# A change to a kernel

A Trainium2 kernel in Tile. Each change is traced through the code before it is run; then its result is given, and at the end why.

## The kernel

This version passes the check below. Parts that the changes do not touch are left out, as marked.

~~~python
from contextlib import ExitStack
import concourse.bass as bass
import concourse.tile as tile
from concourse import bass_isa, mybir
from concourse.bass import ts
from concourse.masks import make_identity
from concourse._compat import with_exitstack
F32 = mybir.dt.float32
BF = mybir.dt.bfloat16
I32 = mybir.dt.int32
AF = mybir.ActivationFunctionType
ALU = mybir.AluOpType
AX = mybir.AxisListType
PSUM = bass.MemoryType.PSUM
# ... lines 15 to 18 left out
def performer_moe_kernel(
# ... lines 20 to 30 left out
    cols: bass.AP,
# ... lines 32 to 36 left out
):
    nc = tc.nc
    P = 128
    T, D = x_in.shape
    NB, NT = 8, 4
    NC = T // P
    TB = NT * P
    KD = D // P
    H, DH, M = 16, 16, 64
    HC = H // KD
    FF = w1.shape[1]
    NF = FF // P
    E = gw.shape[1]
    CAP = T // E
    NJ = CAP // P
    XG = D + E + 1
    NORM = DH ** -0.25
    RATIO = M ** -0.5
    EPS_K = 1e-4
    LN_EPS = 1e-5
    const = ctx.enter_context(tc.tile_pool(name="const", bufs=1))
# ... lines 58 to 72 stand in the diff
    nc.gpsimd.iota(mod_i, pattern=[[-1, P]], base=P, channel_multiplier=1)
    nc.vector.tensor_scalar(mod_i, mod_i, E - 1, None, ALU.bitwise_and)
    same = sp.tile([P, P], BF, name="same")
    nc.vector.tensor_scalar(same, mod_i, 0.0, None, ALU.is_equal)
    before = sp.tile([P, P], BF, name="before")
    nc.gpsimd.affine_select(
        out=before, in_=same, compare_op=ALU.is_gt, fill=0.0,
        base=0, pattern=[[1, P]], channel_multiplier=-1,
    )
    ones_w = sp.tile([P, 2 * P], BF, name="ones_w")
    nc.gpsimd.memset(ones_w, 1.0)
    one_c = sp.tile([P, 1], F32, name="one_c")
    nc.gpsimd.memset(one_c, 1.0)
    pcol = sp.tile([P, 1], F32, name="pcol")
    nc.gpsimd.iota(
        pcol, pattern=[[0, 1]], base=0, channel_multiplier=1,
        allow_small_or_imprecise_dtypes=True,
    )
    ccol = sp.tile([P, NC, NJ], BF, name="ccol")
    nc.gpsimd.iota(
# ... lines 93 to 98 stand in the diff
        allow_small_or_imprecise_dtypes=True,
    )
    def row(i):
        return rows_sb[:, i, :]
    def row_n(i, n):
        return rows_sb[:, i : i + 1, :].to_broadcast([P, n, D])
    def ln_stats(src, n, tag):
        st = small.tile([P, n, 6], F32, tag="st", name=f"st_{tag}")
# ... lines 107 to 113 stand in the diff
        return mv, rs
    def plain(dst, src, mv, rs, i):
        nc.vector.tensor_scalar(
            dst, src, mv[:, i, 0:1], rs[:, i : i + 1], ALU.subtract, ALU.mult
        )
    def affine(dst, src, mv, rs, i, gi, bi):
        nc.vector.scalar_tensor_tensor(
            dst, src, mv[:, i, 0:1], row(gi), ALU.subtract, ALU.mult
# ... lines 122 to 127 stand in the diff
        for i in range(n):
            plain(dst[:, i, :], src[:, i, :], mv, rs, i)
        return mv, rs
    def ln_affine(dst, src, n, gi, bi, tag):
        mv, rs = ln_stats(src, n, tag)
        for i in range(n):
            affine(dst[:, i, :], src[:, i, :], mv, rs, i, gi, bi)
    def transposed(pool, dst, src, tag):
        for c in range(KD):
            pt = pool.tile([P, TB], F32, tag="mm", name=f"pt_{tag}_{c}")
            for t in range(NT):
                nc.tensor.transpose(pt[:, ts(t, P)], src[:, t, ts(c, P)], ident)
            nc.scalar.copy(dst[:, c, :], pt)
    with ExitStack() as attn:
        ps_px = attn.enter_context(tc.tile_pool(name="ps_px", bufs=2, space=PSUM))
        ps_mm = attn.enter_context(tc.tile_pool(name="ps_mm", bufs=3, space=PSUM))
        ps_sm = attn.enter_context(tc.tile_pool(name="ps_sm", bufs=1, space=PSUM))
        wp = attn.enter_context(tc.tile_pool(name="w", bufs=1))
# ... lines 146 to 151 stand in the diff
                x0, x_in[b * TB : (b + 1) * TB, :].rearrange("(t p) d -> p t d", p=P)
            )
            x0s[b] = x0
        wq_sb = wp.tile([P, KD, D], F32, name="wq_sb")
        wk_sb = wp.tile([P, KD, D], F32, name="wk_sb")
        wv_sb = wp.tile([P, KD, D], F32, name="wv_sb")
        wo_sb = wp.tile([P, KD, D], F32, name="wo_sb")
        w1_sb = wp.tile([P, KD, FF], F32, name="w1_sb")
        w2_sb = wp.tile([P, NF, D], F32, name="w2_sb")
        gw_sb = wp.tile([P, KD, E], F32, name="gw_sb")
        pj = wp.tile([P, HC, M], F32, name="pj")
        nc.gpsimd.memset(pj, 0.0)
        nc.sync.dma_start(wk_sb, wk.rearrange("(c p) o -> p c o", p=P))
        nc.sync.dma_start(wq_sb, wq.rearrange("(c p) o -> p c o", p=P))
        nc.scalar.dma_start(cols_sb, cols)
        for h in range(HC):
            nc.scalar.dma_start(pj[h * DH : (h + 1) * DH, h, :], projT)
        nc.vector.tensor_scalar(pj, pj, NORM, None, ALU.mult)
        nc.sync.dma_start(wv_sb, wv.rearrange("(c p) o -> p c o", p=P))
# ... lines 171 to 178 left out
        hsel = wp.tile([P, HC], F32, name="hsel")
        nc.gpsimd.memset(hsel, 0.5 * NORM * NORM)
        nc.gpsimd.affine_select(
            out=hsel, in_=hsel, compare_op=ALU.is_ge, fill=0.0,
            base=0, pattern=[[-DH, HC]], channel_multiplier=1,
        )
        nc.gpsimd.affine_select(
            out=hsel, in_=hsel, compare_op=ALU.is_ge, fill=0.0,
            base=DH - 1, pattern=[[DH, HC]], channel_multiplier=-1,
        )
        v_augs, ctxs = [], []
        for i in range(2):
            va = wp.tile([P, NT, H, DH + 1], F32, name=f"v_aug{i}")
            nc.gpsimd.memset(va, 1.0)
            v_augs.append(va)
            cb = wp.tile([P, H // 2, 2, DH + 1], F32, name=f"ctxb{i}")
            nc.gpsimd.memset(cb, 0.0)
            ctxs.append(cb)
        def project(b, xnT, w_sb, col, tag):
            qT = a1.tile([P, KD, TB], F32, tag=f"{tag}T", name=f"{tag}T_{b}")
            sq = a1.tile([P, KD, TB], F32, tag="sq", name=f"sq{tag}_{b}")
            for c in range(KD):
                pq = ps_mm.tile([P, TB], F32, tag="mm", name=f"p{tag}_{b}_{c}")
                for kc in range(KD):
                    nc.tensor.matmul(
                        pq, w_sb[:, kc, ts(c, P)], xnT[:, kc, :],
                        start=(kc == 0), stop=(kc == KD - 1),
                    )
                nc.vector.tensor_scalar(
                    qT[:, c, :], pq, cols_sb[:, col + c : col + c + 1], None, ALU.add
                )
                nc.scalar.activation(sq[:, c, :], qT[:, c, :], AF.Square)
            pd = ps_sm.tile([P, NT, H], F32, tag="sm", name=f"pd{tag}_{b}")
            for t in range(NT):
                for c in range(KD):
                    nc.tensor.matmul(
                        pd[:, t, c * HC : (c + 1) * HC], sq[:, c, ts(t, P)], hsel,
                        start=True, stop=True,
                    )
            diag = small.tile([P, NT, H], F32, tag=f"diag{tag}", name=f"diag{tag}_{b}", bufs=2)
# ... lines 219 to 225 left out
        def raw_features(qT, t, tag):
            pxs = ps_px.tile([P, 2, KD, HG, M], F32, tag="px", name=tag)
            for c in range(KD):
                for g in range(2):
                    gs = slice(g * 64, (g + 1) * 64)
                    nc.tensor.matmul(
                        pxs[:, g, c, :, :].rearrange("p h m -> p (h m)"),
                        qT[gs, c, ts(t, P)],
# ... lines 234 to 237 left out
        xns, r1s, hTs = {}, {}, {}
        def normalise(b):
            load_x(b)
            xn = a2.tile([P, NT, D], F32, tag="xn", name=f"xn_{b}")
            ln_plain(xn, x0s[b], NT, f"a{b}")
            xns[b] = xn
        def attention(b):
            v_aug, ctxb = v_augs[b % 2], ctxs[b % 2]
            xn = xns.pop(b)
            xnT = a1.tile([P, KD, TB], F32, tag="xnT", name=f"xnT_{b}")
            transposed(ps_mm, xnT, xn, f"x{b}")
            nc.gpsimd.tensor_tensor(xn, xn, row_n(BO, NT), ALU.add)
# ... lines 250 to 254 left out
            kp = a1.tile([P, NT, H, M], F32, tag="kp", name=f"kp_{b}")
            mxk = small.tile([P, NT, H], F32, tag="mxk", name=f"mxk_{b}", bufs=2)
            for t in range(NT):
                pxs = raw_features(kT, t, f"pxk_{b}_{t}")
                for g in range(2):
                    nc.vector.tensor_reduce(
                        head_cols(mxk[:, t, :], g), pxs[:, g, :, :, :], AX.X, ALU.max
# ... lines 262 to 268 left out
            mxt = small.tile([P, H], F32, tag="mxt", name=f"mxt_{b}", bufs=2)
            nc.vector.tensor_reduce(mxt, mxk.rearrange("p t h -> p h t"), AX.X, ALU.max)
            mxa = small.tile([P, H], F32, tag="mxa", name=f"mxa_{b}", bufs=2)
            nc.gpsimd.partition_all_reduce(mxa, mxt, P, bass_isa.ReduceOp.max)
            nstab = small.tile([P, H], F32, tag="nstab", name=f"nstab_{b}", bufs=2)
            nc.vector.tensor_scalar(nstab, mxa, -1.0, None, ALU.mult)
            for t in range(NT):
                pv = ps_mm.tile([P, D], F32, tag="mm", name=f"pv_{b}_{t}")
                for kc in range(KD):
                    nc.tensor.matmul(
                        pv, xnT[:, kc, ts(t, P)], wv_sb[:, kc, :],
                        start=(kc == 0), stop=(kc == KD - 1),
                    )
                nc.vector.tensor_tensor(
# ... lines 283 to 285 left out
                    ALU.add,
# ... lines 287 to 289 left out
            def contexts(pairs):
                for hp in pairs:
                    for h in (2 * hp, 2 * hp + 1):
                        nc.scalar.activation(
                            kp[:, :, h, :], kp[:, :, h, :], AF.Exp, bias=nstab[:, h : h + 1]
# ... lines 295 to 308 left out
            r1 = a2.tile([P, NT, D], F32, tag="r1", name=f"r1_{b}", bufs=3)
            r1s[b] = r1
            qds, qpTs, ats = {}, {}, {}
            def features(t):
                qd = a2.tile([P, H, M], F32, tag="qd", name=f"qd_{b}_{t}")
                pxs = raw_features(qT, t, f"pxq_{b}_{t}")
                for g in range(2):
                    sh = small.tile([P, KD, HG], F32, tag="sh", name=f"sh_{b}_{t}_{g}")
                    nc.vector.tensor_reduce(sh, pxs[:, g, :, :, :], AX.X, ALU.max)
                    nc.vector.tensor_tensor(sh, sh, head_cols(diagq[:, t, :], g), ALU.add)
# ... lines 319 to 325 left out
            def turned(t):
                qd = qds.pop(t)
                qpT = a2.tile([P, H // 2, P], F32, tag="qpT", name=f"qpT_{b}_{t}")
                for g in range(2):
                    pt = ps_mm.tile([P, 4, P], F32, tag="mm", name=f"ptq_{b}_{t}_{g}")
                    for i in range(4):
                        hp = 4 * g + i
                        nc.tensor.transpose(
                            pt[:, i, :],
                            qd[:, 2 * hp : 2 * hp + 2, :].rearrange("p h m -> p (h m)"),
                            ident,
                        )
                    nc.scalar.activation(
                        qpT[:, 4 * g : 4 * g + 4, :], pt, AF.Copy,
                        bias=RATIO * EPS_K, scale=RATIO,
                    )
                qpTs[t] = qpT
            def read(t):
                qpT = qpTs.pop(t)
                po = ps_sm.tile([P, H, DH + 1], F32, tag="sm", name=f"po_{b}_{t}")
# ... lines 346 to 352 left out
                rden = small.tile([P, H], F32, tag="rden", name=f"rden_{b}_{t}")
                nc.vector.reciprocal(rden, po[:, :, DH])
                at = a2.tile([P, H, DH], F32, tag="at", name=f"at_{b}_{t}")
                nc.vector.tensor_tensor(
                    at, po[:, :, 0:DH], rden.unsqueeze(2).to_broadcast([P, H, DH]), ALU.mult
                )
                ats[t] = at
            def projected(t):
                at = ats.pop(t)
                pt = ps_mm.tile([P, KD, P], F32, tag="mm", name=f"pta_{b}_{t}")
                for c in range(KD):
                    nc.tensor.transpose(
                        pt[:, c, :],
                        at[:, c * HC : (c + 1) * HC, :].rearrange("p h d -> p (h d)"),
                        ident,
                    )
                atT = a2.tile([P, KD, P], F32, tag="atT", name=f"atT_{b}_{t}")
                nc.scalar.copy(atT, pt)
                pw = ps_mm.tile([P, D], F32, tag="mm", name=f"pw_{b}_{t}")
# ... lines 372 to 375 left out
                nc.vector.tensor_tensor(r1[:, t, :], pw, xn[:, t, :], ALU.add)
            half = H // 4
            for step in range(NT + 3):
# ... lines 379 to 384 left out
                if step == 1:
                    for g in range(2):
                        gs = slice(g * M, (g + 1) * M)
# ... lines 388 to 395 left out
                if step == 2 and b + 1 < NB:
                    normalise(b + 1)
                yield
        def mlp(b):
            r1 = r1s[b]
            ln_affine(r1, r1, NT, G2, BE2, f"b{b}")
            xaT = a1.tile([P, KD, TB], F32, tag="xaT", name=f"xaT_{b}")
            transposed(ps_mm, xaT, r1, f"a{b}")
            nc.gpsimd.tensor_tensor(r1, r1, row_n(B2, NT), ALU.add)
            yield
            hT = a1.tile([P, NF, TB], F32, tag="hT", name=f"hT_{b}")
            hTs[b] = hT
            for f in range(NF):
                ph = ps_mm.tile([P, TB], F32, tag="mm", name=f"ph_{b}_{f}")
                for c in range(KD):
                    nc.tensor.matmul(
                        ph, w1_sb[:, c, ts(f, P)], xaT[:, c, :],
                        start=(c == 0), stop=(c == KD - 1),
                    )
                nc.scalar.activation(
                    hT[:, f, :], ph, AF.Relu, bias=cols_sb[:, C_B1 + f : C_B1 + f + 1]
                )
                yield
            if b == NB - 1:
                return
            for t in range(NT):
                pw = ps_mm.tile([P, D], F32, tag="mm", name=f"pm_{b}_{t}")
                for f in range(NF):
                    nc.tensor.matmul(
                        pw, hT[:, f, ts(t, P)], w2_sb[:, f, :],
                        start=(f == 0), stop=(f == NF - 1),
                    )
                nc.vector.tensor_tensor(r1[:, t, :], pw, r1[:, t, :], ALU.add)
                yield
        def chosen_from(b, pl):
            lm = small.tile([P, NT], F32, tag="lm", name=f"lm_{b}")
            nc.vector.tensor_reduce(lm, pl, AX.X, ALU.max)
            ex = small.tile([P, NT, E], F32, tag="ex", name=f"ex_{b}")
            nc.vector.tensor_tensor(
                ex, pl, lm.unsqueeze(2).to_broadcast([P, NT, E]), ALU.subtract
            )
            nc.scalar.activation(ex, ex, AF.Exp)
            es = small.tile([P, NT], F32, tag="es", name=f"es_{b}")
            nc.vector.tensor_reduce(es, ex, AX.X, ALU.add)
            nc.vector.reciprocal(es, es)
            sb = scores[:, :, 2 * b : 2 * b + 2, :].rearrange("p k c e -> p c k e")
            nc.vector.tensor_tensor(
                sb, ex.rearrange("p (c k) e -> p c k e", k=2),
                es.rearrange("p (c k) -> p c k", k=2).unsqueeze(3).to_broadcast([P, 2, 2, E]),
                ALU.mult,
            )
            return sb
        def rescale(b, mv, rs, n, t0, sg):
            v2 = small.tile([P, n], F32, tag="v2", name=f"v2_{b}_{t0}")
            nc.gpsimd.tensor_tensor(v2, rs, rs, ALU.mult)
            nc.gpsimd.tensor_tensor(v2, v2, mv[:, :, 1], ALU.mult)
            nc.gpsimd.tensor_scalar(v2, v2, LN_EPS, None, ALU.add)
            nc.gpsimd.tensor_tensor(sg[:, t0 : t0 + n, 0], v2, mhalf[:, :n], ALU.pow)
        def store_inputs(b, xf, sg, sb):
            nc.gpsimd.tensor_copy(
                sg[:, :, 1 : 1 + E].rearrange("p (c k) e -> p c k e", k=2), sb
            )
# ... lines 458 to 470 stand in the diff
                nc.tensor.matmul(
                    pl[:, t, :], xfT[:, c, ts(t, P)], gw_sb[:, c, :],
                    start=(c == 0), stop=(c == KD - 1),
                )
# ... lines 475 to 483 stand in the diff
            xf = a1.tile([P, NT, D], F32, tag="xf", name=f"xf_{b}", bufs=2)
            sg = small.tile([P, NT, E + 1], F32, tag="sg", name=f"sg_{b}", bufs=2)
            mv, rs = ln_plain(xf, x1b, NT, f"e{b}")
            rescale(b, mv, rs, NT, 0, sg)
            store_tokens(b, xf)
            yield
            xfT = a1.tile([P, KD, TB], F32, tag="xfT", name=f"xfT_{b}")
            transposed(ps_mm, xfT, xf, f"f{b}")
            pl = ps_sm.tile([P, NT, E], F32, tag="sm", name=f"pl_{b}")
            for t in range(NT):
                logits(xfT, pl, t)
            store_inputs(b, xf, sg, chosen_from(b, pl))
# ... lines 496 to 502 stand in the diff
            pl = ps_sm.tile([P, NT, E], F32, tag="sm", name=f"pl_{b}")
            pws, lns = {}, {}
            def product(t):
                pws[t] = ps_mm.tile([P, D], F32, tag="mm", name=f"pm_{b}_{t}")
                for f in range(NF):
                    nc.tensor.matmul(
                        pws[t], hT[:, f, ts(t, P)], w2_sb[:, f, :],
                        start=(f == 0), stop=(f == NF - 1),
                    )
            def first(t):
                tt = slice(t, t + 1)
                nc.vector.tensor_tensor(r1[:, t, :], pws.pop(t), r1[:, t, :], ALU.add)
                lns["c", t] = ln_stats(r1[:, tt, :], 1, f"c{b}_{t}")
            def second(t):
                tt = slice(t, t + 1)
                mv, rs = lns.pop(("c", t))
# ... lines 519 to 532 stand in the diff
                nc.scalar.copy(xfT[:, :, ts(t, P)], pt)
                if t > 0:
                    logits(xfT, pl, t - 1)
            for t in range(NT):
                product(t)
# ... lines 538 to 549 stand in the diff
            store_x1(b, x1b)
            for t in range(NT):
                mv, rs = lns.pop(("e", t))
                rescale(b, mv, rs, 1, t, sg)
            store_inputs(b, xf, sg, sb)
        normalise(0)
        for b in range(NB + 1):
            steps = [attention(b)] if b < NB else []
            steps += [mlp(b - 1)] if 0 <= b - 1 < NB else []
            steps += [gate(b - 2)] if 0 <= b - 2 < NB else []
            while steps:
                steps = [s for s in steps if next(s, s) is not s]
        with tc.manual_schedule():
            last(NB - 1)
    order = ctx.enter_context(ExitStack())
    order.enter_context(tc.manual_schedule())
    rp = ctx.enter_context(tc.tile_pool(name="rp", bufs=1))
    ep = ctx.enter_context(tc.tile_pool(name="ep", bufs=2))
    ps_mm = ctx.enter_context(tc.tile_pool(name="ps_me", bufs=4, space=PSUM))
    ps_tr = ctx.enter_context(tc.tile_pool(name="ps_tr", bufs=2, space=PSUM))
    ps_sm = ctx.enter_context(tc.tile_pool(name="ps_se", bufs=2, space=PSUM))
    def load_expert(e):
        w1e = ep.tile([P, KD, FF], F32, tag="w1e", name=f"w1e_{e}")
        nc.sync.dma_start(w1e, f1[e].rearrange("(c p) o -> p c o", p=P))
        w2e = ep.tile([P, NF, D], F32, tag="w2e", name=f"w2e_{e}")
        nc.sync.dma_start(w2e, f2[e].rearrange("(c p) o -> p c o", p=P))
        return w1e, w2e
    W = 2 * P
    pT = ps_tr.tile([P, 2, P], F32, tag="tr", name="pT")
    for k in range(2):
        nc.tensor.transpose(
# ... lines 581 to 591 stand in the diff
        b2s_sb.rearrange("p e d -> p (e d)"),
        b2s.rearrange("e d -> (e d)").partition_broadcast(P),
    )
    hb_i = rp.tile([P, W], I32, tag="kb", name="hb_i", bufs=2)
    nc.vector.tensor_scalar(hb_i, pTf.bitcast(I32), 15, None, ALU.logical_shift_right)
    kh = rp.tile([P, W], F32, tag="kh", name="kh")
    nc.vector.tensor_copy(kh, hb_i)
    kl = rp.tile([P, W], F32, name="kl")
    khs = rp.tile([P, W], F32, tag="kb", name="khs", bufs=2)
    def low_bits():
        lb_i = rp.tile([P, W], I32, tag="kb", name="lb_i", bufs=2)
        nc.vector.tensor_scalar(lb_i, pTf.bitcast(I32), 0x7FFF, None, ALU.bitwise_and)
        yield
        nc.vector.tensor_copy(kl, lb_i)
        yield
        nc.vector.tensor_scalar(khs, kh, 32768.0, None, ALU.mult)
        yield
    def largest(keys, tag, beside):
        u = one_c
        for i in range(15):
            scale = 2.0 ** -(14 if i == 0 else 15 - i)
            junk = rp.tile([P, W], BF, tag="junk", name=f"junk_{tag}{i}")
            cnt = small.tile([P, 1], BF, tag="cnt", name=f"cnt_{tag}{i}")
            with nc.allow_low_precision(reason="whole numbers up to 256"):
                nc.vector.scalar_tensor_tensor(
                    junk, keys, scale, u.to_broadcast([P, W]), ALU.mult, ALU.is_ge,
                    accum_out=cnt,
                )
            pt = ps_sm.tile([P, 1], F32, tag="sm", name=f"ptot_{tag}{i}")
            nc.tensor.matmul(pt, same, cnt, start=True, stop=True)
            eb = small.tile([P, 1], F32, tag="eb", name=f"eb_{tag}{i}")
            nc.vector.tensor_scalar(
                eb, u, 1.0 if i == 0 else 2.0, -0.5, ALU.mult, ALU.add
            )
            next(beside, None)
            un = small.tile([P, 1], F32, tag="un", name=f"un_{tag}{i}")
            nc.vector.scalar_tensor_tensor(un, pt, CAP - 0.5, eb, ALU.is_ge, ALU.add)
# ... lines 629 to 631 left out
    hs = small.tile([P, 1], F32, tag="hs", name="hs")
    nc.vector.tensor_scalar(hs, uh, -0.5, 32768.0, ALU.add, ALU.mult)
    kc = rp.tile([P, W], F32, tag="kh", name="kc")
    nc.vector.scalar_tensor_tensor(kc, khs, hs, kl, ALU.subtract, ALU.add)
    ul = largest(kc, "l", iter(()))
    tl_ = small.tile([P, 1], F32, tag="thl", name="thl")
    nc.vector.tensor_scalar(tl_, ul, -0.5, None, ALU.add)
    above = rp.tile([P, W], BF, name="above")
    nc.vector.tensor_scalar(above, kc, tl_, None, ALU.is_gt)
    at_thr = rp.tile([P, W], BF, name="at_thr")
    nc.vector.tensor_scalar(at_thr, kc, tl_, None, ALU.is_equal)
    rk = rp.tile([P, 2, W], F32, name="rk")
    nc.vector.tensor_tensor_scan(rk[:, 0, :], ones_w, above, 0.0, ALU.mult, ALU.add)
    nc.vector.tensor_tensor_scan(rk[:, 1, :], ones_w, at_thr, 0.0, ALU.mult, ALU.add)
    cn = small.tile([P, 2], BF, tag="cn", name="cn")
    nc.vector.tensor_copy(cn, rk[:, :, W - 1])
    po = ps_sm.tile([P, 2], F32, tag="sm", name="poff")
    nc.tensor.matmul(po, before, cn, start=True, stop=False)
    nc.tensor.matmul(po[:, 1:2], same, cn[:, 0:1], start=False, stop=True)
    for i, mask in enumerate((above, at_thr)):
        nc.vector.scalar_tensor_tensor(
            rk[:, i, :], rk[:, i, :], po[:, i : i + 1], mask, ALU.add, ALU.mult
        )
    val = rp.tile([P, 2, P], F32, name="val")
    nc.vector.tensor_tensor(
        val.rearrange("p k t -> p (k t)"), rk[:, 0, :], rk[:, 1, :], ALU.add
    )
    pv = ps_tr.tile([P, 2, NC // 2, E], F32, tag="tr", name="pslot")
    for k in range(2):
        nc.tensor.transpose(
            pv[:, k, :, :].rearrange("p c e -> p (c e)"), val[:, k, :], ident
        )
    slot_i = rp.tile([P, E, NC], I32, name="slot_i")
    nc.vector.tensor_scalar(
        slot_i.rearrange("p e q -> p q e"), pv.rearrange("p k c e -> p (k c) e"),
        -1.0, None, ALU.add,
    )
    hi_i = rp.tile([P, E, NC], I32, name="hi_i")
    nc.vector.tensor_scalar(hi_i, slot_i, 7, None, ALU.arith_shift_right)
    hi = rp.tile([P, E, NC], BF, name="hi")
    nc.vector.tensor_copy(hi, hi_i)
    lo_i = rp.tile([P, E, NC], I32, name="lo_i")
    nc.vector.tensor_scalar(lo_i, slot_i, P - 1, None, ALU.bitwise_and)
    lo = rp.tile([P, E, NC], BF, name="lo")
    nc.vector.tensor_copy(lo, lo_i)
    hots, idxs = {}, {}
    def mark(e, lo_e):
        num = ep.tile([P, NC, 2, NJ], BF, tag="num", name=f"num_{e}")
        nc.vector.tensor_tensor(
            num[:, :, 0, :], hi[:, e, :].unsqueeze(2).to_broadcast([P, NC, NJ]), jcol,
            ALU.is_equal,
        )
        nc.vector.tensor_tensor(num[:, :, 1, :], num[:, :, 0, :], ccol, ALU.mult)
        nc.vector.tensor_scalar(num[:, :, 0, :], num[:, :, 0, :], pcol, None, ALU.mult)
        hot = ep.tile([P, P, NC], BF, tag="hot", name=f"hot_{e}", bufs=1)
        for h in range(2):
            q = slice(h * NC // 2, (h + 1) * NC // 2)
            nc.vector.tensor_tensor(
                hot[:, :, q], lo_e[:, q].unsqueeze(1).to_broadcast([P, P, NC // 2]),
                lane[:, :, q], ALU.is_equal,
            )
        hots[e] = hot, num
    def number(e):
        hot, num = hots.pop(e)
        pi = ps_sm.tile([P, 2, NJ], F32, tag="sm", name=f"pi_{e}")
        for q in range(NC):
            nc.tensor.matmul(
                pi.rearrange("p a j -> p (a j)"), hot[:, :, q],
                num[:, q, :, :].rearrange("p a j -> p (a j)"),
                start=(q == 0), stop=(q == NC - 1),
            )
        tl = small.tile([P, NJ], F32, tag="tl", name=f"tl_{e}")
        nc.vector.tensor_scalar(tl, pi[:, 1, :], float(P), None, ALU.mult)
        idx = rp.tile([P, NJ], I32, name=f"idx_{e}")
        nc.vector.tensor_tensor(idx, pi[:, 0, :], tl, ALU.add)
        idxs[e] = idx
    def rows_of(dst, table, idx, j):
        this = nc.gpsimd.indirect_dma_start(
            out=dst, out_offset=None, in_=table[:, :],
            in_offset=bass.IndirectOffsetOnAxis(ap=idx[:, j : j + 1], axis=0),
            bounds_check=T - 1, oob_is_err=True,
        )
        behind(table, this)
    scattered = {}
    apart = rp.tile([1, 1], F32, name="apart")
    def scatter(table, e, j, src, op=None):
        kw = {} if op is None else {"compute_op": op}
        nc.gpsimd.memset(apart, 0.0)
        this = nc.gpsimd.indirect_dma_start(
            out=table[:, :],
            out_offset=bass.IndirectOffsetOnAxis(ap=idxs[e][:, j : j + 1], axis=0),
# ... lines 723 to 792 stand in the diff
            rows_o[e] = ep.tile([P, NJ, D], F32, tag="o", name=f"o_{e}")
        o, w2e, hT, g = rows_o[e][:, j, :], ws[e][1], hTs[e], ggs[e][:, j : j + 1]
        pw = ps_mm.tile([P, D], F32, tag="mm", name=f"pwe_{e}_{j}")
        for f in range(NF):
            nc.tensor.matmul(
                pw, hT[:, f, ts(j, P)], w2e[:, f, :], start=(f == 0), stop=(f == NF - 1)
            )
# ... lines 800 to 919 stand in the diff
    from concourse.bass_utils import run_bass_kernel_spmd
    a = {k.removeprefix("L0_"): np.asarray(v) for k, v in inputs.items()}
    def by_partition(v):
        return v.reshape(-1, 128).T
    arrays = {
        "x_in": a["attn_video"].reshape(-1, 256),
        "wq": a["attn_Wq"].T,
        "wk": a["attn_Wk"].T,
        "wv": a["attn_Wv"].T,
        "wo": a["attn_Wo"].T,
        "projT": a["attn_proj"].T,
        "w1": a["attn_W1"].T,
        "w2": a["attn_W2"].T,
        "rows": np.stack(
            [a["attn_" + n] for n in ("bv", "bo", "b2", "g2", "be2", "g3", "be3")]
        ),
        "cols": np.concatenate(
            [by_partition(a["attn_" + n]) for n in ("bq", "bk", "b1")]
            + [by_partition(a["ffn_" + n]) for n in ("b1s", "ln_w", "ln_b")],
            axis=1,
        ),
        "gw": a["ffn_gate_w"].T,
# ... lines 942 to 948 left out
    args = [
# ... lines 950 to 952 left out
    args.append(
        nc.dram_tensor("out_0", arrays["in_x_in"].shape, F32, kind="ExternalOutput").ap()
    )
    with tile.TileContext(nc) as tc:
        performer_moe_kernel(tc, *args)
    r = run_bass_kernel_spmd(nc, [arrays], core_ids=[0])
    return r.results[0]["out_0"].reshape(shape)
~~~

## The check

Each version is built for the chip and then run in the instruction-level simulator with its race detector on. The run must end, and the outputs must be finite and agree with the reference within bounds. A version can fail by a data race, a semaphore race, a deadlock, NaN or inf, wrong values, a read of memory that it has not written, or a refusal by the build. The simulator fills memory that was never written with NaN and refuses most reads of bytes that still belong to an earlier tile. Tile gives a tile its slot at its first write; tiles of one tag take their slots in the order in which the code first writes them, while other ready work may be reordered; a deadlock over slots is found when the kernel is built. The race detector takes semaphore waits and drains, with what follows from them, as order. Queue order serves between TensorE's matmuls and transposes, except in the row-tile case below; on another engine it does not order a compute instruction's write after an earlier compute instruction's read, whatever the distance. It also counts as data races, when nothing orders them, two engines on one PSUM bank and 32-partition quadrant, reads included; two matmuls from different row tiles of one tiling mode into one bank and quadrant; and two Pool instructions in which different Q7 cores both read or both write the same 16 partitions, the cores being counted from each operand's start partition. A wait on an engine's compute instruction covers its earlier compute instructions. Most reads of SBUF or PSUM bytes last written under another tensor's name are refused, padding included.

## Change 1, to the kernel above

~~~diff
--- before.py
+++ after.py
@@ -58,15 +58,14 @@
     small = ctx.enter_context(tc.tile_pool(name="small", bufs=4))
     dram = ctx.enter_context(tc.tile_pool(name="dram", bufs=1, space=DRAM))
     xg = dram.tile([T, XG], F32, name="xg")
-    acc = dram.tile([T, D], F32, name="acc")
-    x1d = dram.tile([T, D], F32, name="x1d")
+    acc = dram.tile([T, 2 * D], F32, name="acc")
+    late = dram.tile([T, D], F32, name="late")
     ident = const.tile([P, P], F32, name="ident")
     make_identity(nc, ident)
     mhalf = const.tile([P, NT], F32, name="mhalf")
     nc.gpsimd.memset(mhalf, -0.5)
     rows_sb = const.tile([P, 7, D], F32, name="rows_sb")
     cols_sb = const.tile([P, cols.shape[1]], F32, name="cols_sb")
-    x1 = const.tile([P, NC, D], F32, name="x1")
     scores = const.tile([P, 2, NC // 2, E], F32, name="scores")
     sp = ctx.enter_context(tc.tile_pool(name="sp", bufs=1))
     mod_i = sp.tile([P, P], I32, name="mod_i")
@@ -93,6 +92,11 @@
         ccol, pattern=[[1, 2], [2, NC // 2], [0, NJ]], base=0, channel_multiplier=0,
         allow_small_or_imprecise_dtypes=True,
     )
+    lane = sp.tile([P, P, NC], BF, name="lane")
+    nc.gpsimd.iota(
+        lane, pattern=[[1, P], [0, NC]], base=0, channel_multiplier=0,
+        allow_small_or_imprecise_dtypes=True,
+    )
     jcol = sp.tile([P, NC, NJ], BF, name="jcol")
     nc.gpsimd.iota(
         jcol, pattern=[[0, NC], [1, NJ]], base=0, channel_multiplier=0,
@@ -107,7 +111,7 @@
         mv = small.tile([P, n, 2], F32, tag="mv", name=f"mv_{tag}")
         rs = small.tile([P, n], F32, tag="rs", name=f"rs_{tag}")
         for i in range(n):
-            nc.vector.bn_stats(st[:, i, :], src[:, i, :])
+            nc.vector.bn_stats(st[:, i, :], src[:, i, 0:D])
             nc.vector.bn_aggr(mv[:, i, :], st[:, i, :])
         nc.gpsimd.tensor_scalar(rs, mv[:, :, 1], LN_EPS, None, ALU.add)
         nc.gpsimd.tensor_tensor(rs, rs, mhalf[:, :n], ALU.pow)
@@ -122,6 +126,14 @@
         )
         nc.vector.scalar_tensor_tensor(
             dst, dst, rs[:, i : i + 1], row(bi), ALU.mult, ALU.add
+        )
+    def shift(mv, rs, n, tag):
+        nb = small.tile([P, n], F32, tag="nb", name=f"nb_{tag}")
+        nc.vector.scalar_tensor_tensor(nb, mv[:, :, 0], -1.0, rs, ALU.mult, ALU.mult)
+        return nb
+    def on_scalar(dst, src, nb, rs, i):
+        nc.scalar.activation(
+            dst, src, AF.Identity, bias=nb[:, i : i + 1], scale=rs[:, i : i + 1]
         )
     def ln_plain(dst, src, n, tag):
         mv, rs = ln_stats(src, n, tag)
@@ -146,6 +158,8 @@
         a2 = attn.enter_context(tc.tile_pool(name="a2", bufs=2))
         a1 = attn.enter_context(tc.tile_pool(name="a1", bufs=1))
         x0s = {}
+        zero = wp.tile([P, NT, D], F32, name="zero")
+        nc.gpsimd.memset(zero, 0.0)
         def load_x(b):
             x0 = a2.tile([P, NT, D], F32, tag="x0", name=f"x0_{b}", bufs=4)
             nc.sync.dma_start(
@@ -458,13 +472,17 @@
             rows_b = xg[b * TB : (b + 1) * TB, :].rearrange("(t p) d -> p t d", p=P)
             nc.sync.dma_start(rows_b[:, :, D:XG], sg)
         def store_tokens(b, xf):
-            for table in (acc, xg[:, 0:D]):
+            for table in (acc[:, 0:D], xg[:, 0:D]):
                 nc.sync.dma_start(
                     table[b * TB : (b + 1) * TB, :].rearrange("(t p) d -> p t d", p=P), xf
                 )
+        def store_zeros(b):
+            nc.sync.dma_start(
+                late[b * TB : (b + 1) * TB, :].rearrange("(t p) d -> p t d", p=P), zero
+            )
         def store_x1(b, x1b):
             nc.sync.dma_start(
-                x1d[b * TB : (b + 1) * TB, :].rearrange("(t p) d -> p t d", p=P), x1b
+                acc[b * TB : (b + 1) * TB, D:].rearrange("(t p) d -> p t d", p=P), x1b
             )
         def logits(xfT, pl, t):
             for c in range(KD):
@@ -475,9 +493,12 @@
         def gate(b):
             x0, r1 = x0s.pop(b), r1s.pop(b)
             ln_affine(r1, r1, NT, G3, BE3, f"c{b}")
+            store_zeros(b)
+            if b == 0:
+                store_zeros(NB - 1)
             yield
             ln_plain(r1, r1, NT, f"d{b}")
-            x1b = x1[:, b * NT : (b + 1) * NT, :]
+            x1b = a1.tile([P, NT, D], F32, tag="x1", name=f"x1_{b}", bufs=2)
             nc.gpsimd.tensor_tensor(x1b, r1, x0, ALU.add)
             store_x1(b, x1b)
             yield
@@ -496,7 +517,7 @@
         def last(b):
             hT = hTs.pop(b)
             x0, r1 = x0s.pop(b), r1s.pop(b)
-            x1b = x1[:, b * NT : (b + 1) * NT, :]
+            x1b = a1.tile([P, NT, D], F32, tag="x1", name=f"x1_{b}", bufs=2)
             xf = a1.tile([P, NT, D], F32, tag="xf", name=f"xf_{b}", bufs=2)
             sg = small.tile([P, NT, E + 1], F32, tag="sg", name=f"sg_{b}", bufs=2)
             xfT = a1.tile([P, KD, TB], F32, tag="xfT", name=f"xfT_{b}")
@@ -519,14 +540,15 @@
                 affine(r1[:, t, :], r1[:, t, :], mv, rs, 0, G3, BE3)
                 lns["d", t] = ln_stats(r1[:, tt, :], 1, f"d{b}_{t}")
             def third(t):
+                mv, rs = lns.pop(("d", t))
+                on_scalar(r1[:, t, :], r1[:, t, :], shift(mv, rs, 1, f"d{b}_{t}"), rs, 0)
+            def fourth(t):
                 tt = slice(t, t + 1)
-                mv, rs = lns.pop(("d", t))
-                plain(r1[:, t, :], r1[:, t, :], mv, rs, 0)
                 nc.vector.tensor_tensor(x1b[:, t, :], r1[:, t, :], x0[:, t, :], ALU.add)
                 lns["e", t] = ln_stats(x1b[:, tt, :], 1, f"e{b}_{t}")
-            def fourth(t):
+            def fifth(t):
                 mv, rs = lns["e", t]
-                plain(xf[:, t, :], x1b[:, t, :], mv, rs, 0)
+                on_scalar(xf[:, t, :], x1b[:, t, :], shift(mv, rs, 1, f"e{b}_{t}"), rs, 0)
                 pt = ps_mm.tile([P, KD, P], F32, tag="mm", name=f"pt_f{b}_{t}")
                 for c in range(KD):
                     nc.tensor.transpose(pt[:, c, :], xf[:, t, ts(c, P)], ident)
@@ -538,12 +560,14 @@
             first(0)
             second(0)
             for t in range(1, NT):
+                third(t - 1)
                 first(t)
-                third(t - 1)
+                fourth(t - 1)
                 second(t)
-                fourth(t - 1)
+                fifth(t - 1)
             third(NT - 1)
             fourth(NT - 1)
+            fifth(NT - 1)
             logits(xfT, pl, NT - 1)
             sb = chosen_from(b, pl)
             store_tokens(b, xf)
@@ -581,11 +605,6 @@
             pT[:, k, :], scores[:, k, :, :].rearrange("p c e -> p (c e)"), ident
         )
     pTf = pT.rearrange("p k t -> p (k t)")
-    lane = rp.tile([P, P, NC], BF, name="lane")
-    nc.gpsimd.iota(
-        lane, pattern=[[1, P], [0, NC]], base=0, channel_multiplier=0,
-        allow_small_or_imprecise_dtypes=True,
-    )
     ws = {0: load_expert(0)}
     b2s_sb = rp.tile([P, E, D], F32, name="b2s_sb")
     nc.sync.dma_start(
@@ -723,70 +742,76 @@
             in_=src, in_offset=None,
             bounds_check=T - 1, oob_is_err=True, **kw,
         )
-        group, those = scattered.setdefault(table.name, (e, []))
-        if group != e:
+        groups = scattered.setdefault(table.name, {})
+        if e not in groups:
             behind(table, this)
-            those = []
-        for other in those:
+        for other in groups.setdefault(e, []):
             tc.declare_no_dep(this.ins, other.ins, reason="different rows")
-        scattered[table.name] = e, those + [this]
+        groups[e].append(this)
+        return this
     def behind(table, this):
-        for other in scattered.get(table.name, (None, []))[1]:
+        groups = scattered.get(table.name, {})
+        for other in groups.get(max(groups, default=0), []):
             tc.add_manual_dep(
                 this.ins, other.ins.name,
                 mybir.DependencyInfo(mybir.DependencyClass.Sync, mybir.DependencyReason.DATA),
                 reason="each tile of a scatter has rows of its own",
             )
-    ys, yTs, ggs, zgs, x1gs, hTs, phs, zs, lns, rows_o = {}, {}, {}, {}, {}, {}, {}, {}, {}, {}
+    ys, yTs, ggs, zgs, zls, hTs, zs, lns, rows_o = {}, {}, {}, {}, {}, {}, {}, {}, {}
+    L0 = E - 3
     def gather(e, js=range(NJ)):
         if e not in ys:
             ys[e] = ep.tile([P, NJ, XG], F32, tag="y", name=f"y_{e}")
         for j in js:
             rows_of(ys[e][:, j, :], xg, idxs[e], j)
-    def gather_x1(e, js=range(NJ)):
-        if e not in x1gs:
-            x1gs[e] = ep.tile([P, NJ, D], F32, tag="x1g", name=f"x1g_{e}")
-        for j in js:
-            rows_of(x1gs[e][:, j, :], x1d, idxs[e], j)
-    def gather_sum(e, js=range(NJ)):
-        if e not in zgs:
-            zgs[e] = ep.tile([P, NJ, D], F32, tag="zg", name=f"zg_{e}")
-        for j in js:
+    def gather_sum(e):
+        zgs[e] = ep.tile([P, NJ, 2 * D], F32, tag="zg", name=f"zg_{e}", bufs=3)
+        for j in range(NJ):
             rows_of(zgs[e][:, j, :], acc, idxs[e], j)
+    def gather_late(e):
+        zls[e] = ep.tile([P, NJ, D], F32, tag="zl", name=f"zl_{e}", bufs=1)
+        for j in range(NJ):
+            rows_of(zls[e][:, j, :], late, idxs[e], j)
+    def sum_late(e):
+        zg = zgs[e][:, :, 0:D]
+        nc.vector.tensor_tensor(zg, zg, zls.pop(e), ALU.add)
     def normalised(e, js=range(NJ)):
         y = ys[e]
-        if e not in ggs:
-            ggs[e] = small.tile([P, NJ], F32, tag="gg", name=f"gg_{e}")
         for j in js:
             nc.vector.tensor_scalar(
                 y[:, j, 0:D], y[:, j, 0:D], y[:, j, D : D + 1], None, ALU.mult
             )
-            nc.vector.tensor_copy(ggs[e][:, j : j + 1], y[:, j, D + 1 + e : D + 2 + e])
-    def turn(e):
-        y = ys.pop(e)
-        yT = ep.tile([P, KD, CAP], F32, tag="yT", name=f"yT_{e}")
-        yTs[e] = yT
+    def keep_scores(e):
+        ggs[e] = small.tile([P, NJ], F32, tag="gg", name=f"gg_{e}")
+        nc.vector.tensor_copy(ggs[e], ys[e][:, :, D + 1 + e])
+    def turn(e, js=range(NJ)):
+        y = ys[e]
+        if e not in yTs:
+            yTs[e] = ep.tile([P, KD, CAP], F32, tag="yT", name=f"yT_{e}")
+        w = len(js) * P
         for c in range(KD):
-            pt = ps_tr.tile([P, CAP], F32, tag="tr", name=f"pt_y{e}_{c}")
-            for j in range(NJ):
-                nc.tensor.transpose(pt[:, ts(j, P)], y[:, j, ts(c, P)], ident)
+            pt = ps_tr.tile([P, w], F32, tag="tr", name=f"pt_y{e}_{c}_{js[0]}")
+            for i, j in enumerate(js):
+                nc.tensor.transpose(pt[:, ts(i, P)], y[:, j, ts(c, P)], ident)
             nc.scalar.activation(
-                yT[:, c, :], pt, AF.Identity,
+                yTs[e][:, c, js[0] * P : js[0] * P + w], pt, AF.Identity,
                 bias=cols_sb[:, C_LNB + c : C_LNB + c + 1],
                 scale=cols_sb[:, C_LNW + c : C_LNW + c + 1],
             )
-    def hidden(e, f):
-        if f == 0:
+    def hidden(e, f, cols=slice(0, CAP)):
+        if e not in hTs:
             hTs[e] = ep.tile([P, NF, CAP], F32, tag="hTe", name=f"hTe_{e}")
         w1e, yT = ws[e][0], yTs[e]
-        ph = ps_mm.tile([P, CAP], F32, tag="mm", name=f"phe_{e}_{f}")
+        ph = ps_mm.tile(
+            [P, cols.stop - cols.start], F32, tag="mm", name=f"phe_{e}_{f}_{cols.start}"
+        )
         for c in range(KD):
             nc.tensor.matmul(
-                ph, w1e[:, c, ts(f, P)], yT[:, c, :], start=(c == 0), stop=(c == KD - 1)
+                ph, w1e[:, c, ts(f, P)], yT[:, c, cols], start=(c == 0), stop=(c == KD - 1)
             )
         col = C_B1S + e * NF + f
         nc.scalar.activation(
-            hTs[e][:, f, :], ph, AF.Gelu_apprx_tanh, bias=cols_sb[:, col : col + 1]
+            hTs[e][:, f, cols], ph, AF.Gelu_apprx_tanh, bias=cols_sb[:, col : col + 1]
         )
     def weighted(e, j):
         if j == 0:
@@ -800,120 +825,133 @@
         nc.scalar.activation(o, pw, AF.Copy, scale=g)
         nc.vector.scalar_tensor_tensor(o, b2s_sb[:, e, :], g, o, ALU.mult, ALU.add)
     def add_rows(e, j):
-        scatter(acc, e, j, rows_o[e][:, j, :], ALU.add)
+        scatter(acc if e < L0 else late, e, j, rows_o[e][:, j, :], ALU.add)
     def load_z(b):
-        zs[b] = ep.tile([P, NT, D], F32, tag="z", name=f"z_{b}", bufs=4)
+        zs[b] = ep.tile([P, NT, 2 * D], F32, tag="z", name=f"z_{b}", bufs=3)
         this = nc.sync.dma_start(
             zs[b], acc[b * TB : (b + 1) * TB, :].rearrange("(t p) d -> p t d", p=P)
         )
         behind(acc, this)
-    def stats(key, t, n):
-        mv, rs = ln_stats(t, n, f"z{key}")
-        lns[key] = mv, rs
-    def apply(key, t, n, part=None):
-        if part in (None, 0):
-            mv, rs = lns[key]
-            nb = small.tile([P, n], F32, tag="nb", name=f"nb_{key}")
-            nc.vector.scalar_tensor_tensor(nb, mv[:, :, 0], -1.0, rs, ALU.mult, ALU.mult)
-            lns[key] = nb, rs
-        nb, rs = lns[key]
-        for i in range(n) if part is None else range(part * n // 2, (part + 1) * n // 2):
-            nc.scalar.activation(
-                t[:, i, :], t[:, i, :], AF.Identity,
-                bias=nb[:, i : i + 1], scale=rs[:, i : i + 1],
-            )
     def S(b):
-        stats(b, zs[b], NT)
-    def A(b, part):
-        apply(b, zs[b], NT, part)
-    def X(b, eng):
+        lns[b] = ln_stats(zs[b], NT, f"z{b}")
+    def A(b, ts_=range(NT)):
+        if ts_[0] == 0:
+            mv, rs = lns[b]
+            lns[b] = shift(mv, rs, NT, f"z{b}"), rs
+        z, (nb, rs) = zs[b], lns[b]
+        for t in ts_:
+            on_scalar(z[:, t, 0:D], z[:, t, 0:D], nb, rs, t)
+    def X(b):
         z = zs.pop(b)
-        eng.tensor_tensor(z, z, x1[:, b * NT : (b + 1) * NT, :], ALU.add)
+        nc.vector.tensor_tensor(z[:, :, 0:D], z[:, :, 0:D], z[:, :, D:], ALU.add)
         nc.sync.dma_start(
-            out[b * TB : (b + 1) * TB, :].rearrange("(t p) d -> p t d", p=P), z
-        )
+            out[b * TB : (b + 1) * TB, :].rearrange("(t p) d -> p t d", p=P), z[:, :, 0:D]
+        )
+    def sum_rows(e, j):
+        zj = zgs[e][:, j, 0:D]
+        nc.vector.tensor_tensor(zj, zj, rows_o[e][:, j, :], ALU.add)
+    def SR(e):
+        lns["r", e] = ln_stats(zgs[e], NJ, f"r{e}")
+    def AR(e, js=range(NJ)):
+        if js[0] == 0:
+            mv, rs = lns["r", e]
+            lns["r", e] = shift(mv, rs, NJ, f"r{e}"), rs
+        z, (nb, rs) = zgs[e], lns["r", e]
+        for j in js:
+            on_scalar(z[:, j, 0:D], z[:, j, 0:D], nb, rs, j)
+    def XR(e):
+        z = zgs[e]
+        nc.vector.tensor_tensor(z[:, :, 0:D], z[:, :, 0:D], z[:, :, D:], ALU.add)
+    def finish_row(e, j):
+        mv, rs = lns.pop(("r", e, j))
+        zj = zgs[e][:, j, :]
+        plain(zj[:, 0:D], zj[:, 0:D], mv, rs, 0)
+        nc.vector.tensor_tensor(zj[:, 0:D], zj[:, 0:D], zj[:, D:], ALU.add)
+    def put_rows(e, js=range(NJ)):
+        for j in js:
+            scatter(out, e, j, zgs[e][:, j, 0:D])
     mark(0, lo[:, 0, :])
     number(0)
     gather(0)
     lo1 = rp.tile([P, NC], BF, name="lo1")
     nc.gpsimd.tensor_copy(lo1, lo[:, 1, :])
-    normalised(0)
-    turn(0)
+    halves = (range(0, NJ // 2), range(NJ // 2, NJ))
+    for js in halves:
+        normalised(0, js)
+        turn(0, js)
+    keep_scores(0)
     ws[1] = load_expert(1)
-    DV, PO = nc.vector, nc.gpsimd
-    A1, A2 = E - 2, E - 1
     beside = {}
-    def at(e, f, *fns):
-        beside.setdefault((e, f), []).extend(fns)
-    n = lambda fn, *a: (lambda: fn(*a))
-    at(0, 0, n(mark, 1, lo1))
-    at(0, 3, n(number, 1))
-    at(0, 4, n(gather, 1))
-    at(0, 8, n(normalised, 1))
+    def at(e, f, fn, *args):
+        beside.setdefault((e, f), []).append(lambda: fn(*args))
+    at(0, 0, mark, 1, lo1)
+    at(0, 3, number, 1)
+    at(0, 4, gather, 1)
+    at(0, 8, normalised, 1)
+    at(0, 8, keep_scores, 1)
     for e in range(2, E):
-        at((e - 2) // 2 if e > 2 else 0, 9 if e % 2 == 0 else 3, n(mark, e, lo[:, e, :]))
-        at((e - 2) // 2 if e > 2 else 0, 10 if e % 2 == 0 else 6, n(number, e))
-        at(e - 1, 0, n(gather, e))
-        at(e - 1, 5, n(normalised, e))
+        k = (e - 2) // 2 if e > 2 else 0
+        at(k, 9 if e % 2 == 0 else 3, mark, e, lo[:, e, :])
+        at(k, 10 if e % 2 == 0 else 6, number, e)
+        at(e - 1, 0, gather, e)
+        at(e - 1, 5, normalised, e)
+        at(e - 1, 5, keep_scores, e)
     for e in range(1, E):
-        at(e - 1, 9, n(turn, e))
+        at(e - 1, 9, turn, e)
         if e + 1 < E:
             at(e, 0, lambda e=e: ws.__setitem__(e + 1, load_expert(e + 1)))
-    at(A1 - 1, 5, n(gather_x1, A1))
-    at(A1 - 2, 5, n(gather_x1, A2))
-    at(A1, 1, n(gather_sum, A1), *[n(load_z, b) for b in range(4)])
-    at(A2, 1, n(gather_sum, A2))
-    at(A1, 4, n(S, 0))
-    at(A1, 6, n(S, 1), n(A, 0, 0))
-    at(A1, 7, n(A, 0, 1))
-    at(A1, 8, n(X, 0, PO), n(load_z, 4), n(S, 2), n(A, 1, None))
-    at(A1, 9, n(X, 1, DV), n(load_z, 5))
-    at(A1, 10, n(A, 2, None), n(S, 3))
-    at(A1, 11, n(X, 2, PO), n(load_z, 6), n(A, 3, None))
-    at(A2, 0, n(X, 3, DV), n(load_z, 7), n(S, 4))
-    at(A2, 2, n(S, 5), n(A, 4, 0))
-    at(A2, 3, n(A, 4, 1))
-    at(A2, 4, n(X, 4, PO), n(S, 6), n(A, 5, 0))
-    at(A2, 5, n(A, 5, 1), n(X, 5, DV))
-    at(A2, 6, n(S, 7), n(A, 6, 0))
-    at(A2, 7, n(A, 6, 1), n(X, 6, PO))
-    def sum_rows(e, j):
-        zj = zgs[e][:, j, :]
-        nc.vector.tensor_tensor(zj, zj, rows_o[e][:, j, :], ALU.add)
-    def finish_rows(e, j):
-        mv, rs = lns.pop((e, j))
-        zj = zgs[e][:, j, :]
-        plain(zj, zj, mv, rs, 0)
-        nc.vector.tensor_tensor(zj, zj, x1gs[e][:, j, :], ALU.add)
-    for j in range(NJ):
-        at(A1, 8 + j, n(sum_rows, A1, j))
-        at(A2, j * 2, lambda j=j: stats((A1, j), zgs[A1][:, j : j + 1, :], 1))
-        at(A2, j * 2 + 1, n(finish_rows, A1, j))
-    at(A2, 8, n(A, 7, None), n(X, 7, DV))
+    for e in range(L0, E):
+        at(e, 1, gather_sum, e)
+        if e > L0:
+            at(e, 2, gather_late, e)
+            at(e, 7, sum_late, e)
+        for j in range(NJ):
+            at(e, 8 + j, sum_rows, e, j)
+    for b in range(3):
+        at(L0, 1, load_z, b)
+    a, b, c = L0, L0 + 1, L0 + 2
+    plan = [
+        (a, 6, S, 0), (a, 8, S, 1), (a, 9, A, 0), (a, 10, X, 0), (a, 10, load_z, 3),
+        (a, 10, A, 1), (a, 10, S, 2), (a, 11, X, 1), (a, 11, load_z, 4), (a, 11, A, 2),
+        (b, 0, X, 2), (b, 0, load_z, 5), (b, 0, S, 3), (b, 2, A, 3, range(0, 2)),
+        (b, 3, A, 3, range(2, 4)), (b, 3, S, 4), (b, 5, X, 3), (b, 5, load_z, 6),
+        (b, 6, SR, a),
+        (b, 8, A, 4), (b, 8, S, 5), (b, 9, X, 4), (b, 9, load_z, 7), (b, 9, A, 5),
+        (b, 10, AR, a), (b, 10, X, 5), (b, 10, S, 6), (b, 11, A, 6), (b, 11, XR, a),
+        (c, 0, X, 6), (c, 0, S, 7), (c, 2, A, 7, range(0, 2)), (c, 3, A, 7, range(2, 4)),
+        (c, 3, SR, b), (c, 4, X, 7), (c, 5, AR, b, range(0, 2)), (c, 6, AR, b, range(2, 4)),
+        (c, 7, XR, b), (c, 8, put_rows, a), (c, 9, put_rows, b),
+    ]
+    for item in plan:
+        at(*item)
     for e in range(E):
-        for f in range(NF):
-            hidden(e, f)
-            for fn in beside.get((e, f), []):
-                fn()
+        if e == 0:
+            for js in halves:
+                for f in range(NF):
+                    hidden(e, f, slice(js[0] * P, (js[-1] + 1) * P))
+                    if js[0] > 0:
+                        for fn in beside.get((e, f), []):
+                            fn()
+        else:
+            for f in range(NF):
+                hidden(e, f)
+                for fn in beside.get((e, f), []):
+                    fn()
         for j in range(NJ):
             weighted(e, j)
-            if e < A2:
+            if e < E - 1:
                 add_rows(e, j)
-            else:
-                sum_rows(e, j)
-                stats((e, j), zgs[e][:, j : j + 1, :], 1)
             for fn in beside.get((e, 8 + j), []):
                 fn()
-            if e == A2:
-                if j == 1:
-                    for i in range(NJ):
-                        scatter(out, A1, i, zgs[A1][:, i, :])
-                if j >= 1:
-                    finish_rows(e, j - 1)
-                    scatter(out, e, j - 1, zgs[e][:, j - 1, :])
+            if e == E - 1:
+                if j > 0:
+                    finish_row(e, j - 1)
+                    if j == NJ - 1:
+                        put_rows(e, range(j))
+                lns["r", e, j] = ln_stats(zgs[e][:, j : j + 1, :], 1, f"r{e}_{j}")
         ws.pop(e)
-    finish_rows(A2, NJ - 1)
-    scatter(out, A2, NJ - 1, zgs[A2][:, NJ - 1, :])
+    finish_row(E - 1, NJ - 1)
+    put_rows(E - 1, range(NJ - 1, NJ))
 def kernel(**inputs):
     import numpy as np
     import concourse.bacc as bacc
~~~

### Trace

1. The hunks in order.
- `acc` becomes [T, 2D] (sum and x1 side by side); `x1d` and the SBUF `x1` go; DRAM `late` [T, D] is new.
- `lane` moves from `rp` to `sp`.
- `bn_stats` reads `src[:, i, 0:D]`.
- New helpers `shift` (tag nb) and `on_scalar`.
- New tile `zero` in `wp`; `store_zeros` writes `late`; `store_x1` writes `acc[:, D:]`.
- `x1b` becomes an `a1` tile, tag x1, bufs 2.
- `last` gets five stages.
- `scatter` keeps a list per expert; `behind` uses the highest group.
- `zg` and `z` double in width, bufs 3; new tag `zl`, bufs 1.
- `turn` and `hidden` work in halves for expert 0.
- A new plan covers the last three experts.

2. Sizes. The input is reshaped to 256 columns, so D=256, KD=2. NB·TB gives T=4096, NC=32. W=256=2·P and `pv` [P,2,16,E] with (c e)=128 give E=8, CAP=512, NJ=4, XG=265. The beside slots 8+j follow f in range(NF), so NF=8. L0=5, and a, b, c = 5, 6, 7.

3. Is `late` fully written? The loop runs `gate(b-2)` for b up to 8, so gates 0..6. Each calls `store_zeros(b)`, and gate 0 adds block 7. All eight blocks are covered. `acc[:, 0:D]` and `acc[:, D:]` are both stored in `gate` and in `last`.

4. SBUF in the attention phase, per partition. Removed: `x1` 32·256·4 = 32 KiB. Added: `lane` 128·32·2 = 8 KiB, `zero` 4 KiB, tag x1 2×4 = 8 KiB. Net −12 KiB.

5. SBUF in the expert phase. `x1` −32. `lane` only moves. x1g −8. zg goes from 2×4 to 3×8, +16. zl +4. z goes from 4×4 to 3×8, +8. Net −12 KiB. PSUM tiles in the halves are [P,256] fp32, within one bank.

6. `last`: order for t=1 is third(0), first(1), fourth(0), second(1), fifth(0). Each `lns` key is written before it is popped: c0, d0, then d0 popped, c1, e0, d1. Can tags mv/rs (4 slots) run out? The "e" statistics stay alive until `rescale` at the end. Allocation order: c0, d0, c1, e0, d1, c2, e1, d2, c3, e2, d3, e3.
- At c3: live e0, e1; d2 was read by third(2) just before. c3 fits.
- At e2: live e0, e1, c3, so e2 is the fourth slot.
- At d3, inside second(3): `affine` reads c3 first, then `ln_stats` writes d3 into the slot of c3, whose readers precede it.
- At e3: live e0, e1, e2, d3. third(3) has read d3's mv in `shift` and rs in `on_scalar` before fourth(3). The slot frees without a cycle.
Tag mm has 3 slots with four `product(t)` first: product(3) needs first(0), which does not depend on later TensorE work. The transposes of fifth(0) need a slot: pws0 was reused by pws3, and pws1 is freed by first(1), written before fifth(0). No cycle.

7. Values of the three late experts. `acc` holds xf plus experts 0..4. Expert 5 adds to `late`, expert 6 adds to `late`, expert 7 scatters no sum.
- e=5: zg = acc rows + o5.
- e=6: `gather_late` at (6,2) follows the adds of 5; zg = acc + late(o5) + o6.
- e=7: `gather_late` at (7,2) follows the adds of 6; zg = acc + o5 + o6 + o7.
A token in both 5 and 7 gets the complete value last provided the writes to `out` are ordered blocks, 5, 6, 7. Code order: X(7) at (c,4), put_rows a at (c,8), b at (c,9), c at j=3 and after. That is correct.

8. Are the scatters ordered? For `put_rows(a)`: first scatter, `e not in groups`, `behind` finds an empty dict (`max` default 0, `.get` gives []). The other three carry `declare_no_dep` against the same group only. For group b: `behind` is called on j=0 before `setdefault`, so it waits on all four of group 5, as the old code did. Scatters j=1..3 of group 6 get no manual edge. They are issued later on the Pool queue than j=0, whose dispatch waited for those semaphores; the Trainium skill, "DMA: Bandwidth & Descriptors", states that the wait happens on the issuing sequencer before dispatch. So they follow the wait. Group 7 is the same, with `put_rows(7, range(3))` then j=3. For `late`: group 5 first, `gather_late(6)` behind group 5, group 6 behind 5, `gather_late(7)` behind group 6. The write of group 6 after the reads of `gather_late(6)` is left to Tile's history on the tile; `sum_late(6)` at (6,7) precedes `weighted(6,·)` on VectorE as well. `gather_sum(6)`, `(7)` and every `load_z` take `behind(acc)` on group 4, the last group.

9. Slots of z (3). Loads 0,1,2 at (5,1). load_z(3) follows X(0), 4 follows X(1), 5 follows X(2), 6 follows X(3), 7 follows X(4). Each reuse waits on a store written earlier. S(3) at (b,0) follows load 3; S(7) at (c,0) follows load 7 at (b,9).

10. Slots zg (3): three tiles in all. zl (1): zl_7 at (7,2) after `sum_late(6)`. gg (4): gg_e is written at (e-1,5) and last read in expert e, at most two live. y (2): y_e gathered at (e-1,0); y_{e-2} was finished by `turn(e-2)` earlier (y_0 by `keep_scores(0)`). o (2): o_7 needs o_5, whose readers end in expert 5.

11. mv/rs/nb slots in the plan. mv is freed at `shift`, rs after the activations. rs order: S0, S1, S2, S3, S4, SRa, S5, S6, S7, SRb, then r7_0..3.
- At S5 (b,8): A4 is just before; live SRa and at most S4.
- At S6 (b,10): AR a and A5 precede it.
- At SRb (c,3): A7 precedes it.
- r7_j is freed by `finish_row` one step later.
Never more than four unresolved. `A` with `range(2,4)` has `ts_[0]==2` and reuses the stored (nb, rs). SR a at (b,6) follows `sum_rows(5,·)`; SR b at (c,3) follows `sum_rows(6,·)` at (6,8..11). For e=7, `sum_rows` runs in beside before `ln_stats`.

12. Expert 0 in halves. js=0..1 then 2..3; `turn` writes yT columns 0:256 then 256:512, `hidden` reads the same slices, and the beside work runs only in the second half. `keep_scores` reads column D+1+e, untouched by `normalised`. `hidden`'s parameter `cols` shadows a name it does not otherwise use. The rebinding of `a, b, c` is followed only by helpers with their own parameters or loop variables.

13. Operand legality. `on_scalar` uses [P,1] SBUF bias and scale, the form of the removed `apply`. The removed GpSimd adds are now VectorE with both inputs starting at partition 0. The gather into `zg` reads full 512-column rows of `acc`; the accumulate scatter sends 256 columns into `table[:, :]` of 512 columns. That is a new shape mismatch: the source row is half of the destination row. Whether the builder takes the length from the source or refuses it, the Trainium skill does not say. The gather from `xg` and scatters to `out` and `late` match in width.

14. Weighing. Space shrinks, all new buffers are written before their reads, no slot cycle appears, and sums are complete. The riskiest accesses are the half-row accumulate into the wide `acc`, and the cross-group writes to `out`, closed by `behind(table, this)` under `if e not in groups`. The printed lines show no certain fault, so a pass is expected, with a build refusal of the half-row scatter the main alternative.

Verdict before the run: it passes the check (chance of passing: 66 in 100).

### Result

The version passed the check.

## Why change 1 passed

A near version failed with a data race:

~~~text
RaceCondition: Single-core race (core 0)
WRITE(acc_64) without proper synchronization with prior op READ(acc_64) that updates DMAHW1_49 to 160, but this WRITE only waited on DMAHW1_49 >= 144. Both are SDMA packets (numbered per (queue, engine) ring, over the whole run, in the order their producers registered them): prior is packets on HWDGE queue of SP (qSPDynamicHW) engines 0,1,2,3,4,5,6,7,8,9,10,11,12,13,14,15 (#62 on engine 0); current is packet #52 on SWDGE queue 0 (qPoolDynamic) engine 8: different DMA queues, and nothing but a waited semaphore orders packets across queues. Remedy: wait the earlier DMA's semaphore before issuing [cut]
[cut]
~~~

From that version to this one (the hunks that bear on the fault; 5 others are left out):

~~~diff
--- before.py
+++ after.py
@@ -60,4 +60,5 @@
     xg = dram.tile([T, XG], F32, name="xg")
     acc = dram.tile([T, 2 * D], F32, name="acc")
+    late = dram.tile([T, D], F32, name="late")
     ident = const.tile([P, P], F32, name="ident")
     make_identity(nc, ident)
@@ -760,4 +769,11 @@
         for j in range(NJ):
             rows_of(zgs[e][:, j, :], acc, idxs[e], j)
+    def gather_late(e):
+        zls[e] = ep.tile([P, NJ, D], F32, tag="zl", name=f"zl_{e}", bufs=1)
+        for j in range(NJ):
+            rows_of(zls[e][:, j, :], late, idxs[e], j)
+    def sum_late(e):
+        zg = zgs[e][:, :, 0:D]
+        nc.vector.tensor_tensor(zg, zg, zls.pop(e), ALU.add)
     def normalised(e, js=range(NJ)):
         y = ys[e]
@@ -810,9 +826,5 @@
         nc.vector.scalar_tensor_tensor(o, b2s_sb[:, e, :], g, o, ALU.mult, ALU.add)
     def add_rows(e, j):
-        this = scatter(acc, e, j, rows_o[e][:, j, :], ALU.add)
-        for load in loads:
-            tc.declare_no_dep(
-                this.ins, load.ins, reason="what this adds to is written over in the result"
-            )
+        scatter(acc if e < L0 else late, e, j, rows_o[e][:, j, :], ALU.add)
     def load_z(b):
         zs[b] = ep.tile([P, NT, 2 * D], F32, tag="z", name=f"z_{b}", bufs=3)
@@ -820,11 +832,5 @@
             zs[b], acc[b * TB : (b + 1) * TB, :].rearrange("(t p) d -> p t d", p=P)
         )
-        behind(acc, this, L0 - 1)
-        for e in range(L0, E):
-            for other in scattered[acc.name].get(e, []):
-                tc.declare_no_dep(
-                    this.ins, other.ins, reason="what that adds to is written over in the result"
-                )
-        loads.append(this)
+        behind(acc, this)
     def S(b):
         lns[b] = ln_stats(zs[b], NT, f"z{b}")
@@ -897,4 +903,7 @@
     for e in range(L0, E):
         at(e, 1, gather_sum, e)
+        if e > L0:
+            at(e, 2, gather_late, e)
+            at(e, 7, sum_late, e)
         for j in range(NJ):
             at(e, 8 + j, sum_rows, e, j)
~~~

The weak place is the DRAM table `acc`. `load_z` reads it from the SP queue while experts 5 and 6 are still scatter-adding from the Pool queue. The line `scatter(acc if e < L0 else late, e, j, rows_o[e][:, j, :], ALU.add)` ends all writes to `acc` with expert 4. `behind(acc, this)` then makes each load wait on that group. `gather_late` and `sum_late` bring the contributions of experts 5 and 6 back from `late`.

The near version sent those adds to `acc` and removed the edges between them and the loads with `tc.declare_no_dep(this.ins, load.ins, ...)`. Its message shows a write of `acc_64` on qPoolDynamic against an earlier read on qSPDynamicHW. The write waited for 144 where 160 was needed, which is one DMA's increment of 16 short. The pair is likely an `add_rows` of expert 5 or 6 and one `load_z`.

The rule is in the message: only a waited semaphore orders packets across queues. The Trainium skill, "DMA: Bandwidth & Descriptors", agrees that the completion semaphore is the only ordering a kernel has between DMAs. The raced rows are later overwritten in `out` by `put_rows`, so wrong output on a chip is doubtful (not run).

The trace in hindsight. Steps 7 and 8 decided it: `acc` holds only experts 0..4, and every load waits on group 4.

Step 10 is false for expert 1. It says "gg_e is written at (e-1,5)", but gg_1 is written at (0,8), and gg_0 before the loop. It says "y_e gathered at (e-1,0)", but y_1 is gathered at (0,4). The slot counts still hold.

NF=8 in step 2 was inferred from the slots `8 + j`, since FF is not printed.

The result settles the doubt of step 13 for the build and the simulator: the 256-column accumulate into the 512-column `acc` is accepted and gives matching values. On the chip it is not run.

To carry over. When a DRAM table is both scatter-accumulated from the Pool queue and loaded from the SP queue, list every write issued after the first load. Check that each one goes to another table or waits on the load's completion semaphore; `declare_no_dep` on overlapping rows removes that wait.
